# A change to a kernel

A Trainium2 kernel in Tile. Each change is traced through the code before it is run; then its result is given, and at the end why.

## The kernel

This version passes the check below. Parts that the changes do not touch are left out, as marked.

~~~python
from contextlib import ExitStack
from itertools import islice
import concourse.bass as bass
import concourse.tile as tile
from concourse import mybir
from concourse._compat import with_exitstack
from concourse.masks import make_identity
F32 = mybir.dt.float32
BF16 = mybir.dt.bfloat16
I32 = mybir.dt.int32
I8 = mybir.dt.int8
AF = mybir.ActivationFunctionType
ALU = mybir.AluOpType
AX = mybir.AxisListType
PSUM = bass.MemoryType.PSUM
P = 128
N = 384
NT = N // P
F = 1024
KC = F // P
E = 6528
EC = E // P
GROUP = 4
FIRST = 2
HN = N // 2
HK = KC // 2
WARM = 36
LATE = 4
ON_VECTOR = 384
H = 16
D = F // H
I = 352
ICS = [(0, 128), (128, 128), (256, 96)]
EPS = 1e-5
QMAX = 127.0
SCALE = 0.125
NO_EDGE = -8e30
def row_bcast(ap, n):
    return bass.AP(tensor=ap.tensor, offset=ap.offset, ap=[[0, P], [1, n]])
@with_exitstack
def gnn_ffn_kernel(ctx: ExitStack, tc: tile.TileContext, a: dict, out: bass.AP):
    nc = tc.nc
    const = ctx.enter_context(tc.tile_pool(name="const", bufs=1))
    small = ctx.enter_context(tc.tile_pool(name="small", bufs=2))
    act = ctx.enter_context(tc.tile_pool(name="act", bufs=5))
    w = ctx.enter_context(tc.tile_pool(name="w", bufs=8))
    ffn = ctx.enter_context(tc.tile_pool(name="ffn", bufs=1))
    rows_p = ctx.enter_context(tc.tile_pool(name="rows", bufs=3))
    ps_mm = ctx.enter_context(tc.tile_pool(name="ps_mm", bufs=2, space=PSUM))
    ps_tp = ctx.enter_context(tc.tile_pool(name="ps_tp", bufs=2, space=PSUM))
    ctx.enter_context(tc.manual_schedule(engines={mybir.EngineType.PE, mybir.EngineType.SP, mybir.EngineType.Pool}))
    def load_w(name, j):
        wt = w.tile([P, F], F32, name="wt")
        nc.sync.dma_start(wt, a[name][j])
        return wt
    x = act.tile([P, NT, F], F32, name="actT")
    for t in range(NT):
        if t == NT - 1:
            wq_first = [load_w("wq", o) for o in range(FIRST)]
        nc.sync.dma_start(x[:, t, :], a["x"][t * P : (t + 1) * P, :])
    bias_rows = const.tile([5 * KC, P], F32)
    etw = const.tile([P, 4], F32)
    clip = const.tile([P, 2], F32)
    biv_b = const.tile([P, F], F32)
    ident = const.tile([P, P], F32)
    make_identity(nc, ident)
    turned = ctx.enter_context(tc.tile_pool(name="turned", bufs=1))
    ph1_stack = ExitStack()
    ph1 = ph1_stack.enter_context(tc.tile_pool(name="ph1", bufs=2))
    edges_i = ph1.tile([EC, 3, P], I32, name="edges_i", bufs=1)
    nc.gpsimd.dma_start(bias_rows, a["biases"])
    nc.gpsimd.dma_start(etw, row_bcast(a["L0_gnn_edge_type_weights"], 4))
    nc.gpsimd.dma_start(clip[:, 0:1], row_bcast(a["L0_ffn_clip_x"], 1))
    nc.gpsimd.dma_start(clip[:, 1:2], row_bcast(a["L0_ffn_clip_down"], 1))
    for j, name in enumerate(("src", "dst", "edge_type_5")):
        nc.gpsimd.dma_start(edges_i[:, j, :], a[name].rearrange("(c p) -> c p", p=P))
    ahead = ph1.tile([P, GROUP * P], F32, name="ahead", bufs=1)
    nc.gpsimd.iota(ahead, pattern=[[1, GROUP * P]], base=0, channel_multiplier=-1, allow_small_or_imprecise_dtypes=True)
    nowhere = const.tile([P, EC], F32)
    nc.gpsimd.iota(nowhere, pattern=[[P, EC]], base=1 << 20, channel_multiplier=1, allow_small_or_imprecise_dtypes=True)
    quarter_eps = const.tile([P, 1], F32)
    nc.vector.memset(quarter_eps, 0.25 * EPS)
    def rstd_of(rstd, var, name, beside=None):
        u = small.tile([P, 1], F32, name=f"u{name}")
        nc.scalar.activation(u, var, AF.Sqrt, bias=quarter_eps, scale=0.25)
        quarter = small.tile([P, 1], F32, name=f"quarter{name}")
        nc.vector.tensor_scalar(quarter, var, 0.25, 0.25 * EPS, op0=ALU.mult, op1=ALU.add)
        if beside:
            beside()
        r0 = small.tile([P, 1], F32, name=f"r{name}")
        nc.vector.reciprocal(r0, u)
        s1 = small.tile([P, 1], F32, name=f"s{name}")
        nc.vector.scalar_tensor_tensor(s1, r0, quarter, u, op0=ALU.mult, op1=ALU.add)
        nc.vector.reciprocal(rstd, s1)
    def all_max(col, ps_tile, factor=None):
        nc.tensor.transpose(ps_tile, col.to_broadcast([P, P]), ident)
        m = small.tile([P, 1], F32, name="allmax")
        if factor is None:
            nc.vector.tensor_reduce(m, ps_tile, axis=AX.X, op=ALU.max)
        else:
            scaled = small.tile([P, P], F32, name="allscaled", bufs=1)
            nc.vector.tensor_tensor_reduce(
                scaled, ps_tile, factor.to_broadcast([P, P]), 1.0, 0.0, op0=ALU.mult, op1=ALU.max, accum_out=m
            )
        return m
    w_scale = ffn.tile([P, 2, 3], F32)
    wd_scale = ffn.tile([P, KC], F32)
    nc.gpsimd.memset(w_scale, 0.0)
    mask = ffn.tile([P, NT, N], F32)
    sig = ffn.tile([P, 2], F32)
    per_max = ffn.tile([P, 5], F32)
    ident_b = const.tile([P, P], BF16)
    later = ph1.tile([P, GROUP * P], F32, name="later", bufs=1)
    bias = const.tile([P, 5 * KC], F32)
    w8 = const.tile([P, 4], F32)
    def right_sums(src, pool, name, in_place=True):
        b11, b21, b12, b22 = src[:, :HK, :HN], src[:, HK:, :HN], src[:, :HK, HN:], src[:, HK:, HN:]
        new = pool.tile([P, 3 if in_place else 4, HK, HN], F32, name=name, bufs=1)
        t2, t3, t4 = (new[:, j] for j in range(3))
        t1 = b12 if in_place else new[:, 3]
        def steps():
            for o, i0, i1 in ((t3, b22, b12), (t1, b12, b11), (t2, b22, t1), (t4, b21, t2)):
                for k in range(0, HK, 2):
                    nc.vector.tensor_sub(o[:, k : k + 2], i0[:, k : k + 2], i1[:, k : k + 2])
                    yield
        return (b11, b21, b22, t1, t2, t3, t4), steps()
    def left_sums(wa, wb, pool):
        half = HK * P
        s1 = pool.tile([P, half], F32, name="s1")
        s2 = pool.tile([P, half], F32, name="s2")
        def steps():
            nc.vector.tensor_add(s1, wb[:, :half], wb[:, half:])
            yield
            nc.vector.tensor_sub(s2, s1, wa[:, :half])
            yield
            nc.vector.tensor_sub(wb[:, :half], wa[:, :half], wb[:, :half])
            yield
        return (s1, s2), steps()
    freed = []
    def project2(wa, wb, sums, right, da, db, bias_a, bias_b, pool, name, aside=None):
        half = HK * P
        s1, s2 = sums
        b11, b21, b22, t1, t2, t3, t4 = right
        a1, a2, b1, b2 = da[:, :HN], da[:, HN:], db[:, :HN], db[:, HN:]
        def product(left, r):
            z = pool.tile([P, HN], F32, name=name)
            for k in range(HK):
                nc.tensor.matmul(
                    z, left[:, k * P : (k + 1) * P], r[:, k, :], start=(k == 0), stop=(k == HK - 1)
                )
                yield
            return z
        def other():
            if aside:
                aside()
        def add(dst, z, b, with_):
            nc.vector.scalar_tensor_tensor(dst, z, b, with_, op0=ALU.add, op1=ALU.add)
        z = yield from product(wa[:, :half], b11)
# ... lines 159 to 168 left out
        nc.scalar.activation(b2, z, AF.Identity, bias=bias_b)
# ... lines 170 to 181 left out
        yield
    def in_turn(*steps):
        steps = list(steps)
        while steps:
            for s in list(steps):
                try:
                    yield next(s)
                except StopIteration:
                    steps.remove(s)
    def run(steps):
        for _ in steps:
            pass
    xnT = act.tile([P, KC, N], F32, name="actT")
    qT = act.tile([P, KC, N], F32, name="actT")
    kT = act.tile([P, KC, N], F32, name="actT")
    vT = act.tile([P, KC, N], F32, name="actT")
    with ph1_stack:
        key_row_d = tc.dram_tile([1, E], F32, name="key_row_d")
        mask_d = tc.dram_tile([N * N, 1], F32, name="mask_d")
        key_row = ph1.tile([EC, P], F32, name="key_row", bufs=1)
        key_b = []
        def load_keys():
            c0 = len(key_b) * 4 * GROUP
            part = ph1.tile([P, 4 * GROUP * P], F32, name="key_b", bufs=3)
            n = min(4 * GROUP, EC - c0) * P
            nc.gpsimd.dma_start(part[:, :n], row_bcast(key_row_d[:, c0 * P : c0 * P + n], n))
            key_b.append(part)
        ed = const.tile([P, 3, EC], F32)
        key = const.tile([P, EC], F32)
        value = const.tile([P, EC], F32)
        edges_f = ph1.tile([EC, 3, P], F32, name="edges_f", bufs=1)
        ps_p = ph1_stack.enter_context(tc.tile_pool(name="ps_p", bufs=4, space=PSUM))
# ... lines 214 to 216 left out
        root = small.tile([P, 1], F32, name="root")
        nc.vector.memset(root, 1.0)
        nc.scalar.activation(root, root, AF.Sqrt)
        mv1 = small.tile([P, NT, 2], F32, name="mv1")
        rstd1 = small.tile([P, NT], F32, name="rstd1")
        pm_first = [ps_mm.tile([P, N], F32, name="mm") for _ in range(FIRST)]
        def row_stats(t):
            st = small.tile([P, 2, 6], F32, name="st")
            for j in range(2):
                nc.vector.bn_stats(st[:, j, :], x[:, t, j * 512 : (j + 1) * 512])
            nc.vector.bn_aggr(mv1[:, t, :], st.rearrange("p a b -> p (a b)"))
            rstd_of(rstd1[:, t : t + 1], mv1[:, t, 1:2], "1")
        def normalise(t):
            xn = rows_p.tile([P, F], F32, name="row")
            for j in range(2):
                hs = slice(j * 512, (j + 1) * 512)
                nc.vector.tensor_scalar(
                    xn[:, hs], x[:, t, hs], mv1[:, t, 0:1], rstd1[:, t : t + 1], op0=ALU.subtract, op1=ALU.mult
                )
            return xn
        def turn(t, xn, g):
            pt = ps_tp.tile([P, 4, P], F32, name="tp")
            for j in range(4):
                c = 4 * g + j
                nc.tensor.transpose(pt[:, j, :], xn[:, c * P : (c + 1) * P], ident)
            for j in range(0, 4, 2):
                c = 4 * g + j
                nc.scalar.copy(xnT[:, c : c + 2, t * P : (t + 1) * P], pt[:, j : j + 2, :])
        def q_first(o, t, ks=range(KC)):
            ts = slice(t * P, (t + 1) * P)
            for k in ks:
                nc.tensor.matmul(
                    pm_first[o][:, ts], wq_first[o][:, k * P : (k + 1) * P], xnT[:, k, ts],
                    start=(k == 0), stop=(k == KC - 1),
                )
        pt = ps_tp.tile([P, P], F32, name="tp")
        for _ in range(WARM):
            nc.tensor.transpose(pt, ident, ident)
        row_stats(0)
        xn = normalise(0)
# ... lines 257 to 267 left out
        nc.vector.scalar_tensor_tensor(
            key_row, edges_f[:, 0, :], float(N), edges_f[:, 1, :], op0=ALU.mult, op1=ALU.add
        )
        nc.gpsimd.dma_start(key_row_d.rearrange("a (c p) -> (a c) p", p=P), key_row)
        for _ in range(3):
            load_keys()
        nc.gpsimd.memset(mask, NO_EDGE)
        xn = normalise(2)
        q_first(0, 1)
        q_first(1, 1, range(6))
        turn(2, xn, 0)
        q_first(1, 1, range(6, KC))
        turn(2, xn, 1)
        wneg = small.tile([P, 4], F32, name="wneg")
        nc.vector.tensor_scalar(wneg, etw, -1.0, None, op0=ALU.mult)
        wnab = small.tile([P, 4], F32, name="wnab")
        nc.vector.tensor_tensor(wnab, wneg, etw, op=ALU.min)
        wexp = small.tile([P, 4], F32, name="wexp")
        nc.scalar.activation(wexp, wnab, AF.Exp)
        wln = small.tile([P, 4], F32, name="wln")
        nc.scalar.activation(wln, wexp, AF.Ln, bias=1.0)
        pt = ps_tp.tile([P, 512], F32, name="tp")
        nc.tensor.transpose(pt[:, : 5 * KC], bias_rows, ident[: 5 * KC, : 5 * KC])
        wq_next = [load_w("wq", o) for o in (2, 3)]
        sums_next, steps = left_sums(*wq_next, ph1)
        run(steps)
        nc.vector.tensor_copy(bias, pt[:, : 5 * KC])
        x_right, steps = right_sums(xnT, ph1, "x_right", in_place=False)
        run(steps)
        q_first(0, 2)
        nc.scalar.activation(qT[:, 0, :], pm_first[0], AF.Identity, bias=bias[:, 0:1])
        pt = ps_tp.tile([P, 3, EC], F32, name="tp")
        for j in range(3):
            nc.tensor.transpose(pt[:, j, :], edges_f[:, j, :], ident[:EC, :EC])
        nc.vector.tensor_copy(ed, pt)
        q_first(1, 2)
        nc.scalar.activation(qT[:, 1, :], pm_first[1], AF.Identity, bias=bias[:, 1:2])
        nc.vector.scalar_tensor_tensor(key, ed[:, 0, :], float(N), ed[:, 1, :], op0=ALU.mult, op1=ALU.add)
        def tables():
            wpos = small.tile([P, 4], F32, name="wpos")
            nc.vector.tensor_scalar(wpos, etw, 0.0, None, op0=ALU.max)
            nc.vector.tensor_copy(ident_b, ident)
            nc.vector.tensor_scalar(later, ahead, 0.0, None, op0=ALU.is_gt)
            yield
            ty = small.tile([P, EC], F32, name="ty")
            nc.vector.tensor_scalar(ty, ed[:, 2, :], -1.0, None, op0=ALU.add)
            wrap = small.tile([P, EC], F32, name="wrap")
            nc.vector.tensor_scalar(wrap, ty, 0.0, 4.0, op0=ALU.is_lt, op1=ALU.mult)
            yield
            ty1 = small.tile([P, EC], F32, name="ty1")
            nc.vector.tensor_add(ty1, ty, wrap)
            ty2 = small.tile([P, EC], F32, name="ty2")
            nc.vector.tensor_scalar(ty2, ty1, 0.0, 3.0, op0=ALU.max, op1=ALU.min)
            yield
            off = small.tile([P, P], F32, name="off")
            nc.vector.tensor_scalar(off, ident, 0.0, NO_EDGE, op0=ALU.is_equal, op1=ALU.mult)
            wsp = small.tile([P, 4], F32, name="wsp")
            nc.vector.tensor_add(wsp, wpos, wln)
            nc.vector.tensor_scalar(w8, wsp, 1.0 / SCALE, None, op0=ALU.mult)
            yield
            for t in range(NT):
                nc.vector.scalar_tensor_tensor(
                    mask[:, t, t * P : (t + 1) * P], ident, w8[:, 3:4], off, op0=ALU.mult, op1=ALU.add
                )
            yield
            nc.gpsimd.dma_start(mask_d.rearrange("(t p m) a -> p t (m a)", t=NT, p=P), mask)
            nc.vector.tensor_scalar(value, ty2, 0.0, w8[:, 0:1], op0=ALU.is_equal, op1=ALU.mult)
            for k in range(1, 4):
                vk = small.tile([P, EC], F32, name="vk")
                nc.vector.tensor_scalar(vk, ty2, float(k), w8[:, k : k + 1], op0=ALU.is_equal, op1=ALU.mult)
                nc.vector.tensor_add(value, value, vk)
                yield
        dup = const.tile([P, EC], F32)
        place = const.tile([P, EC], I32)
        def mask_groups():
            before = []
            landed = mybir.DependencyInfo(mybir.DependencyClass.Sync, mybir.DependencyReason.DATA)
            for c0 in range(0, EC, GROUP):
                n = min(GROUP, EC - c0)
                k0 = c0 // (4 * GROUP) * (4 * GROUP)
                keys = key_b[c0 // (4 * GROUP)]
                for c in range(c0, c0 + n):
                    left = (c0 + n - c) * P
                    junk = ph1.tile([P, GROUP * P], F32, name="junk")
                    nc.vector.scalar_tensor_tensor(
                        junk[:, :left], keys[:, (c - k0) * P : (c - k0) * P + left], key[:, c : c + 1], later[:, :left],
                        op0=ALU.is_equal, op1=ALU.mult, accum_out=dup[:, c : c + 1],
                    )
                    yield
                cs = slice(c0, c0 + n)
                kept = small.tile([P, n], F32, name="kept")
                nc.vector.scalar_tensor_tensor(kept, dup[:, cs], 0.0, key[:, cs], op0=ALU.is_equal, op1=ALU.mult)
                gone = small.tile([P, n], F32, name="gone")
                nc.vector.scalar_tensor_tensor(gone, dup[:, cs], 0.0, nowhere[:, cs], op0=ALU.is_gt, op1=ALU.mult)
                nc.vector.tensor_add(place[:, cs], kept, gone)
                group = []
                for c in range(c0, c0 + n):
# ... lines 365 to 370 left out
                    for other in before:
                        tc.add_manual_dep(ins.ins, other.ins.name, landed, reason="the last of equal edges wins")
# ... lines 373 to 378 left out
            for other in before:
                tc.add_manual_dep(back.ins, other.ins.name, landed, reason="the mask is whole")
        groups = mask_groups()
        def bias_of(b):
            return bias[:, b * KC : (b + 1) * KC]
        todo = [(name, o) for name in ("wq", "wk", "wv", "wiq") for o in range(0, KC, 2)][FIRST // 2 :]
        todo.append(("wik", 0))
        q2 = act.tile([P, KC, N], F32, name="actT")
# ... lines 387 to 421 left out
    ffn_w = ctx.enter_context(tc.tile_pool(name="ffn_w", bufs=1))
    wgT = ffn_w.tile([P, KC, I], BF16)
    wuT = ffn_w.tile([P, KC, I], BF16)
    wdT = ffn_w.tile([P, 3, F], BF16)
    wd_late = ffn_w.tile([P, LATE, I], BF16)
    v2 = act.tile([P, NT, F], F32, name="actT")
    outT = act.tile([P, KC, N], F32, name="actT")
    def quantise_rows(wn, rows, n, scale, on_scalar=False, wq=None):
        mx = small.tile([P, 1], F32, name="wmx")
        nc.vector.tensor_reduce(mx[:rows], wn[:rows, :n], axis=AX.X, op=ALU.max, apply_absolute_value=True)
        nc.vector.tensor_scalar(scale, mx[:rows], 1.0 / QMAX, None, op0=ALU.mult)
        rs = small.tile([P, 1], F32, name="wrs")
        nc.vector.reciprocal(rs[:rows], scale)
        w8b = rows_p.tile([P, F], I8, name="w8b", bufs=1)
        nc.scalar.activation(w8b[:rows, :n], wn[:rows, :n], AF.Copy, scale=rs[:rows])
        if wq is None:
            wq = rows_p.tile([P, F], BF16, name="wqi", bufs=2)
# ... lines 439 to 446 left out
    def quantising():
        ahead = []
        def load_row():
            name, m, j = units[len(ahead)]
            i0, rows = ICS[j] if m < 2 else (j * P, P)
            wn = rows_p.tile([P, F], F32, name="row")
            nc.sync.dma_start(wn[:rows, : F if m < 2 else I], a[name][i0 : i0 + rows, :])
            ahead.append(wn)
        load_row()
        load_row()
        yield
        for u, (name, m, j) in enumerate(units):
            wn = ahead[u]
            if len(ahead) < len(units):
                load_row()
            if m < 2:
                rows = ICS[j][1]
                quantised.append(quantise_rows(wn, rows, F, w_scale[:rows, m, j : j + 1], on_scalar=u < 3))
            else:
                late = wd_late[:, j - KC + LATE, :] if j >= KC - LATE else None
                quantised.append(quantise_rows(wn, P, I, wd_scale[:, j : j + 1], wq=late))
            yield
    def turning():
        for u, (_, m, j) in enumerate(units[: len(units) - LATE]):
            wq = quantised[u]
            if m < 2:
                i0, rows = ICS[j]
                pt = ps_tp.tile([P, KC, P], BF16, name="tp")
                for k in range(KC):
                    nc.tensor.transpose(pt[:, k, :rows], wq[:rows, k * P : (k + 1) * P], ident_b[:rows, :rows])
                nc.scalar.copy((wgT, wuT)[m][:, :, i0 : i0 + rows], pt[:, :, :rows])
            else:
                pt = ps_tp.tile([P, 3, P], BF16, name="tp")
                for ic, (i0, rows) in enumerate(ICS):
                    nc.tensor.transpose(pt[:rows, ic, :], wq[:, i0 : i0 + rows], ident_b)
                nc.scalar.copy(wdT[:, 0:2, j * P : (j + 1) * P], pt[:, 0:2, :])
                nc.scalar.copy(wdT[:96, 2, j * P : (j + 1) * P], pt[:96, 2, :])
            yield
    prep, turns = quantising(), turning()
    next(prep)
    nc.sync.dma_start(biv_b, row_bcast(a["L0_gnn_biv"], F))
    with ExitStack() as ph:
        at = ph.enter_context(tc.tile_pool(name="at", bufs=4))
        pair_p = ph.enter_context(tc.tile_pool(name="pair", bufs=2))
        ps_sc = ph.enter_context(tc.tile_pool(name="ps_sc", bufs=4, space=PSUM))
        def inner_k(p):
            k2 = pair_p.tile([P, 2, N], F32, name="k2")
            if p == 0:
                (wa, wb), sums = wq_next, sums_next
            else:
                wa, wb = (load_w("wik", p + j) for j in range(2))
                sums, steps = left_sums(wa, wb, turned)
                run(steps)
            b0 = 4 * KC + p
            return k2, project2(
                wa, wb, sums, k_right, k2[:, 0], k2[:, 1], bias[:, b0 : b0 + 1], bias[:, b0 + 1 : b0 + 2],
                ps_mm, "mm",
            )
        def inner_v(c):
            cs = slice(c * 256, (c + 1) * 256)
            wt = []
            for j in range(2):
                wt.append(w.tile([P, F], F32, name="wt"))
                nc.sync.dma_start(
                    wt[j].rearrange("p (k o) -> p k o", k=HK),
                    a["wiv"][j * HK : (j + 1) * HK, :, cs].rearrange("k p o -> p k o"),
                )
            def steps():
                for t in range(NT):
                    pm = ps_mm.tile([P, 256], F32, name="mm")
                    for k in range(KC):
                        k0 = k % HK * 256
                        nc.tensor.matmul(
                            pm, vT[:, k, t * P : (t + 1) * P], wt[k // HK][:, k0 : k0 + 256],
                            start=(k == 0), stop=(k == KC - 1),
                        )
                        if k < KC - 1:
                            yield
                    freed.append(nc.vector.tensor_add(v2[:, t, cs], pm, biv_b[:, cs]).ins)
                    yield
            return steps()
        taken = []
        def scores(q2, k2):
            e = [at.tile([P, NT, N], F32, name="e") for _ in range(2)]
            mn = [small.tile([P, NT], F32, name=f"mn{h}") for h in range(2)]
            sm = [small.tile([P, NT], F32, name=f"sm{h}") for h in range(2)]
            for ts in ((0, 1), (2,)):
                ps = {(t, h): ps_sc.tile([P, N], F32, name="sc") for t in ts for h in range(2)}
                for t in ts:
                    for h in range(2):
                        hs = slice(h * D, (h + 1) * D)
                        nc.tensor.matmul(
                            ps[t, h], q2[hs, t * P : (t + 1) * P], k2[hs, :], start=True, stop=True
                        )
                for t in ts:
                    for h in range(2):
                        s = at.tile([P, N], F32, name="s")
                        taken.append(nc.vector.tensor_tensor_reduce(
                            s, ps[t, h], mask[:, t, :], -SCALE, 3.0e38, op0=ALU.add, op1=ALU.min,
                            accum_out=mn[h][:, t : t + 1],
                        ).ins)
                        nc.scalar.activation(
                            e[h][:, t, :], s, AF.Exp, bias=mn[h][:, t : t + 1], scale=-1.0,
                            accum_out=sm[h][:, t : t + 1],
                        )
                if t < NT - 1:
                    yield e
            for h in range(2):
                rs = small.tile([P, NT], F32, name=f"rs{h}")
                nc.vector.reciprocal(rs, sm[h])
                for t in range(NT):
                    nc.vector.tensor_scalar(e[h][:, t, :], e[h][:, t, :], rs[:, t : t + 1], None, op0=ALU.mult)
            yield e
        def weigh(p, e):
            eT = [[None] * NT for _ in range(2)]
            for m in range(NT):
                for h in range(2):
                    pt = ps_tp.tile([P, N], F32, name="tp")
                    for t in range(NT):
                        nc.tensor.transpose(pt[:, t * P : (t + 1) * P], e[h][:, t, m * P : (m + 1) * P], ident)
                    eT[h][m] = at.tile([P, N], F32, name="eTs", bufs=6)
                    nc.scalar.copy(eT[h][m], pt)
                yield
            pav = ps_sc.tile([P, N], F32, name="sc")
            for m in range(NT):
                for h in range(2):
                    c0 = (2 * p + h) * D
                    nc.tensor.matmul(
                        pav[h * D : (h + 1) * D, :], v2[:, m, c0 : c0 + D], eT[h][m],
                        start=(m == 0), stop=(m == NT - 1),
                    )
            nc.vector.tensor_copy(outT[:, p, :], pav)
            yield
        def out_group(wo, t, g, ks, pm):
            gs = slice(g * 512, (g + 1) * 512)
            for k in ks:
                nc.tensor.matmul(
                    pm, outT[:, k, t * P : (t + 1) * P], wo[k][:, gs], start=(k == 0), stop=(k == KC - 1)
                )
                yield
        def take(steps, n):
            for _ in range(n):
                if next(steps, "end") == "end":
                    return
        NP = H // 2
        k2_next, first = inner_k(0)
        run(first)
        e_before = None
        for p in range(NP):
            if p % 2 == 0:
                k2 = k2_next
            sc = scores(q2[:, p], k2[:, p % 2])
            wg = weigh(p - 1, e_before) if p else iter(())
            if p == NP - 1:
                early = [(t, g, ps_mm.tile([P, 512], F32, name="mm")) for t, g in ((0, 0), (0, 1))]
                fill, n = (s for t, g, pm in early for s in out_group(wo, t, g, range(NP - 2), pm)), 2 * (NP - 2)
            elif p % 2:
                k2_next, fill = inner_k(p + 1)
                n = 7 * HK + 1
            else:
                fill, n = inner_v(p // 2), NT * KC
            if p == NP - 2:
                x = act.tile([P, NT, F], F32, name="actT")
                bo_b = w.tile([P, F], F32, name="wt")
                nc.sync.dma_start(bo_b, row_bcast(a["L0_gnn_bo"], F))
                for t in range(NT):
                    nc.sync.dma_start(x[:, t, :], a["x"][t * P : (t + 1) * P, :])
            done = 0
            def fill_to(sixteenths):
                nonlocal done
                upto = n * sixteenths // 16
                take(fill, upto - done)
                done = upto
            def turn_prepared(at):
                if at in ((12,) if p == 0 else (2,) if p in (1, 3) else (2, 14)):
                    take(turns, 1)
            def quantise_prepared(at):
                if at in ((2, 6, 12) if p == 0 else (2,) if p in (1, 3) else (2, 14)):
                    if p or at == 12:
                        with tc.issue_after(freed[-1] if p and at == 2 else taken[-1]):
                            take(prep, 1)
                    else:
                        take(prep, 1)
            fill_to(3 if p % 2 else 2)
            turn_prepared(2)
            if p == 0:
                quantise_prepared(2)
            next(sc)
            for j, m in enumerate((6, 9, 12)):
                fill_to(m)
                turn_prepared(m)
                quantise_prepared(m)
                if p and m == 6:
                    quantise_prepared(2)
                take(wg, 1)
                if p == NP - 2:
                    for g in range(2):
                        gs = slice(g * 512, (g + 1) * 512)
                        nc.vector.tensor_add(x[:, j, gs], x[:, j, gs], bo_b[:, gs])
            if p == NP - 2:
                wo = [load_w("wo", k) for k in range(KC)]
            fill_to(14)
            turn_prepared(14)
            run(fill)
            e_before = next(sc)
            quantise_prepared(14)
            take(wg, 1)
        wg = weigh(NP - 1, e_before)
        third = (1, 0, ps_sc.tile([P, 512], F32, name="sc"))
        more = out_group(wo, *third[:2], range(NP - 1), third[2])
        take(more, 4)
        for t, g, pm in early:
            run(out_group(wo, t, g, [NP - 2], pm))
        early.append(third)
        for _ in range(NT):
            take(wg, 1)
            take(more, 1)
        run(wg)
        early.append((1, 1, ps_sc.tile([P, 512], F32, name="sc")))
        run(out_group(wo, *early[-1][:2], range(NP - 1), early[-1][2]))
        ctx.enter_context(
            tc.manual_schedule(engines={mybir.EngineType.DVE, mybir.EngineType.Activation})
        )
        xn = act.tile([P, NT, F], F32, name="actT")
        row_max = small.tile([P, NT], F32, name="row_max")
        open_groups = {(t, g): pm for t, g, pm in early}
        def residual(t, c0, width, part, pm, st, hi, before):
            cs = slice(c0, c0 + width)
            nc.vector.tensor_tensor_reduce(
                x[:, t, cs], pm[:, :width], x[:, t, cs], 1.0, before, op0=ALU.add, op1=ALU.max, accum_out=hi
            )
            for c in range(c0, c0 + width, part):
                nc.vector.bn_stats(st[:, c // part, :], x[:, t, c : c + part])
        def least(t, c0, width, lo, before):
            if before is None:
                nc.vector.tensor_reduce(lo, x[:, t, c0 : c0 + width], axis=AX.X, op=ALU.min)
            else:
                part_lo = small.tile([P, 1], F32, name="part_lo")
                nc.vector.tensor_reduce(part_lo, x[:, t, c0 : c0 + width], axis=AX.X, op=ALU.min)
                nc.vector.tensor_tensor(lo, part_lo, before, op=ALU.min)
        def normalise(t, st, row, last_least):
            nc.vector.bn_aggr(row[:, 2::4], st.rearrange("p a b -> p (a b)"))
            mean = row[:, 2:3]
            minus = small.tile([P, 1], F32, name="minus")
            nc.gpsimd.tensor_scalar(minus, mean, -1.0, None, op0=ALU.mult)
            nc.gpsimd.tensor_copy(row[:, 3:4], mean)
            rstd = small.tile([P, 1], F32, name="rstd2")
            rstd_of(rstd, row[:, 6:7], "2", last_least)
            far = small.tile([P, 4], F32, name="far")
# ... lines 696 to 703 left out
        for t in range(NT):
# ... lines 705 to 708 left out
            st = small.tile([P, F // part, 6], F32, name=f"st2_{part}")
            row = small.tile([P, 7], F32, name="row7")
            for g, (c0, width) in enumerate(groups):
                pm = open_groups.get((t, g)) if t < NT - 1 else None
                ks = [NP - 1]
                if pm is None:
                    pool, name = (ps_mm, "mm") if g < 2 else (ps_sc, "sc")
                    pm, ks = pool.tile([P, 512], F32, name=name), range(KC)
# ... lines 717 to 733 left out
    with ExitStack() as ph:
        ff = ph.enter_context(tc.tile_pool(name="ff", bufs=3))
        ps_x = ph.enter_context(tc.tile_pool(name="ps_x", bufs=4, space=PSUM))
        wd_scale_b = ff.tile([P, F], F32, name="wd_scale_b", bufs=1)
        hT = ff.tile([P, 3, N], F32, name="hT", bufs=1)
        nc.gpsimd.memset(hT[:, 2, :], 0.0)
        hmx = small.tile([P, 4], F32, name="hmx")
        nc.gpsimd.memset(hmx, 0.0)
        pt = ps_x.tile([P, 512], F32, name="x")
        xnT = [[None, None] for _ in range(NT)]
        homes = ((ps_tp, "tp"), (ps_x, "x"), (ps_mm, "mm"))
        def turn(t):
            pool, name = homes[t]
            for g in range(2):
                xnT[t][g] = pool.tile([P, 4, P], F32, name=name)
                for j in range(4):
                    c = 4 * g + j
                    nc.tensor.transpose(xnT[t][g][:, j, :], xn[:, t, c * P : (c + 1) * P], ident)
        def turn_late(j):
            pl = ps_x.tile([P, 2, 3, P], BF16, name="x")
            for u in range(2):
                for ic, (i0, rows) in enumerate(ICS):
                    nc.tensor.transpose(pl[:rows, u, ic, :], wd_late[:, j + u, i0 : i0 + rows], ident_b)
            return pl
        def copy_late(j, pl):
            c0 = (KC - LATE + j) * P
            for i0, i1, rows in ((0, 2, P), (2, 3, 96)):
                nc.vector.tensor_copy(
                    wdT[:rows, i0:i1, c0 : c0 + 2 * P].rearrange("p i (u q) -> p i u q", u=2),
                    pl[:rows, :, i0:i1, :].rearrange("p u i q -> p i u q"),
                )
        def keep_turning(n, to):
            for _ in range(n):
                nc.tensor.transpose(to, ident, ident)
# ... lines 768 to 775 left out
        rx = small.tile([P, 1], F32, name="ar0")
# ... lines 777 to 780 left out
        gu_scale = small.tile([P, 2, 3], F32, name="gu_scale")
        nc.gpsimd.tensor_scalar(gu_scale, w_scale, sx, None, op0=ALU.mult)
        x8 = ff.tile([P, KC, N], I8, name="x8", bufs=1)
        xqT = ff.tile([P, KC, N], BF16, name="xqT", bufs=1)
        def part(tile, t, g):
            return tile[:, 4 * g : 4 * g + 4, t * P : (t + 1) * P]
# ... lines 787 to 796 left out
        idle = small.tile([P, 1], F32, name="idle")
        nc.scalar.activation(idle, clip[:, 0:1], AF.Silu)
        for col, ic, c0, width in ((0, 0, 0, N), (1, 1, 0, N), (2, 2, 0, 2 * P), (3, 2, 2 * P, P)):
            i0, rows = ICS[ic]
            cs = slice(c0, c0 + width)
            pg = ps_mm.tile([P, N], F32, name="mm")
            pu = ps_x.tile([P, N], F32, name="x")
# ... lines 804 to 810 left out
            sl = ff.tile([P, N], F32, name="sl")
# ... lines 812 to 818 left out
        for g in range(2):
            pt = ps_tp.tile([P, 4, P], F32, name="tp")
# ... lines 821 to 825 left out
        def residual_first(t, gs, pool, name):
            pa = pool.tile([P, 512], F32, name=name)
            nc.tensor.matmul(pa[:, : gs.stop - gs.start], ident, x[:, t, gs], start=True, stop=False)
            return pa
        with_x[2] = residual_first(1, slice(0, 512), ps_x, "x")
        mx = small.tile([P, 1], F32, name="hmax")
        scaled = small.tile([P, 4], F32, name="hscaled")
# ... lines 833 to 835 left out
        pt = ps_tp.tile([P, P], F32, name="tp")
        sh = all_max(mx, pt)
        rh = small.tile([P, 1], F32, name="ar1")
        nc.vector.reciprocal(rh, sh)
        with_x[4] = residual_first(2, slice(0, 256), ps_tp, "tp")
        h8 = ff.tile([P, 3, N], I8, name="h8", bufs=1)
        hq = ff.tile([P, 3, N], BF16, name="hq", bufs=1)
        def cast(ics, t):
            ts = slice(t * P, (t + 1) * P)
            nc.vector.tensor_copy(hq[:, ics, ts], h8[:, ics, ts])
# ... lines 846 to 855 left out
        for t in range(NT):
            ts = slice(t * P, (t + 1) * P)
            for g in range(2):
                gs = slice(g * 512, (g + 1) * 512)
                pool, name = (ps_mm, "mm") if g == 0 else (ps_x, "x")
                pm = pool.tile([P, 512], F32, name=name)
# ... lines 862 to 865 left out
                y = ff.tile([P, 512], F32, name="y", bufs=6)
# ... lines 867 to 872 left out
        for n, width in ((2, 512), (4, 256)):
            t, ts, gs, y = late[n]
            nc.tensor.matmul(with_x[n][:, :width], ident, y[:, :width], start=False, stop=True)
            z = ff.tile([P, 512], F32, name="z", bufs=2)
            nc.scalar.copy(z[:, :width], with_x[n][:, :width])
            nc.scalar.dma_start(out[ts, gs.start : gs.start + width], z[:, :width])
        for n, c0 in ((5, 0), (4, 256)):
# ... lines 880 to 883 left out
def _out_blocks(w):
    b = w.reshape(KC, P, KC, P)
    return b.transpose(0, 3, 2, 1).reshape(KC, P, F)
def _in_blocks(w):
    return w.T.reshape(KC, P, F)
def kernel(**inputs):
# ... lines 890 to 906 left out
    for name, arr in host.items():
        arr = np.ascontiguousarray(arr)
        arrays[f"in_{name}_dram"] = arr
        aps[name] = nc.dram_tensor(
            f"in_{name}_dram", arr.shape, mybir.dt.from_np(arr.dtype), kind="ExternalInput"
        ).ap()
    out = nc.dram_tensor("out_0_dram", (N, F), F32, kind="ExternalOutput").ap()
# ... lines 914 to 918 left out
~~~

## The check

Each version is built for the chip and then run in the instruction-level simulator with its race detector on. The run must end, and the outputs must be finite and agree with the reference within bounds. A version can fail by a data race, a semaphore race, a deadlock, NaN or inf, wrong values, a read of memory that it has not written, or a refusal by the build. The simulator fills memory that was never written with NaN and refuses most reads of bytes that still belong to an earlier tile. Tile gives a tile its slot at its first write; tiles of one tag take their slots in the order in which the code first writes them, while other ready work may be reordered; a deadlock over slots is found when the kernel is built.

## Change 1, to the kernel above

~~~diff
--- before.py
+++ after.py
@@ -1,5 +1,5 @@
 from contextlib import ExitStack
-from itertools import islice
+from itertools import chain, islice
 import concourse.bass as bass
 import concourse.tile as tile
 from concourse import mybir
@@ -24,7 +24,7 @@
 FIRST = 2
 HN = N // 2
 HK = KC // 2
-WARM = 36
+WARM = 26
 LATE = 4
 ON_VECTOR = 384
 H = 16
@@ -58,22 +58,22 @@
         if t == NT - 1:
             wq_first = [load_w("wq", o) for o in range(FIRST)]
         nc.sync.dma_start(x[:, t, :], a["x"][t * P : (t + 1) * P, :])
-    bias_rows = const.tile([5 * KC, P], F32)
-    etw = const.tile([P, 4], F32)
-    clip = const.tile([P, 2], F32)
-    biv_b = const.tile([P, F], F32)
+    bias_rows = const.tile([6 * KC, P], F32)
+    row = const.tile([1, 6], F32)
+    ones = const.tile([1, P], F32)
     ident = const.tile([P, P], F32)
     make_identity(nc, ident)
     turned = ctx.enter_context(tc.tile_pool(name="turned", bufs=1))
     ph1_stack = ExitStack()
     ph1 = ph1_stack.enter_context(tc.tile_pool(name="ph1", bufs=2))
     edges_i = ph1.tile([EC, 3, P], I32, name="edges_i", bufs=1)
-    nc.gpsimd.dma_start(bias_rows, a["biases"])
-    nc.gpsimd.dma_start(etw, row_bcast(a["L0_gnn_edge_type_weights"], 4))
-    nc.gpsimd.dma_start(clip[:, 0:1], row_bcast(a["L0_ffn_clip_x"], 1))
-    nc.gpsimd.dma_start(clip[:, 1:2], row_bcast(a["L0_ffn_clip_down"], 1))
+    nc.gpsimd.dma_start(bias_rows[: 5 * KC], a["biases"])
+    nc.gpsimd.dma_start(bias_rows[5 * KC :], a["L0_gnn_biv"].rearrange("(c p) -> c p", p=P))
     for j, name in enumerate(("src", "dst", "edge_type_5")):
         nc.gpsimd.dma_start(edges_i[:, j, :], a[name].rearrange("(c p) -> c p", p=P))
+    for c0, n, name in ((0, 4, "L0_gnn_edge_type_weights"), (4, 1, "L0_ffn_clip_x"), (5, 1, "L0_ffn_clip_down")):
+        nc.gpsimd.dma_start(row[:, c0 : c0 + n], a[name].rearrange("(a n) -> a n", a=1))
+    nc.gpsimd.memset(ones, 1.0)
     ahead = ph1.tile([P, GROUP * P], F32, name="ahead", bufs=1)
     nc.gpsimd.iota(ahead, pattern=[[1, GROUP * P]], base=0, channel_multiplier=-1, allow_small_or_imprecise_dtypes=True)
     nowhere = const.tile([P, EC], F32)
@@ -111,7 +111,9 @@
     per_max = ffn.tile([P, 5], F32)
     ident_b = const.tile([P, P], BF16)
     later = ph1.tile([P, GROUP * P], F32, name="later", bufs=1)
-    bias = const.tile([P, 5 * KC], F32)
+    NB = 6 * KC
+    bias = const.tile([P, NB + 6], F32)
+    etw, clip = bias[:, NB : NB + 4], bias[:, NB + 4 : NB + 6]
     w8 = const.tile([P, 4], F32)
     def right_sums(src, pool, name, in_place=True):
         b11, b21, b12, b22 = src[:, :HK, :HN], src[:, HK:, :HN], src[:, :HK, HN:], src[:, HK:, HN:]
@@ -278,6 +280,13 @@
         turn(2, xn, 0)
         q_first(1, 1, range(6, KC))
         turn(2, xn, 1)
+        pt = ps_tp.tile([P, 512], F32, name="tp")
+        nc.tensor.transpose(pt[:, :NB], bias_rows, ident[:NB, :NB])
+        nc.tensor.matmul(pt[:, NB : NB + 6], ones, row, start=True, stop=True)
+        wq_next = [load_w("wq", o) for o in (2, 3)]
+        sums_next, steps = left_sums(*wq_next, ph1)
+        run(steps)
+        nc.vector.tensor_copy(bias, pt[:, : NB + 6])
         wneg = small.tile([P, 4], F32, name="wneg")
         nc.vector.tensor_scalar(wneg, etw, -1.0, None, op0=ALU.mult)
         wnab = small.tile([P, 4], F32, name="wnab")
@@ -286,12 +295,6 @@
         nc.scalar.activation(wexp, wnab, AF.Exp)
         wln = small.tile([P, 4], F32, name="wln")
         nc.scalar.activation(wln, wexp, AF.Ln, bias=1.0)
-        pt = ps_tp.tile([P, 512], F32, name="tp")
-        nc.tensor.transpose(pt[:, : 5 * KC], bias_rows, ident[: 5 * KC, : 5 * KC])
-        wq_next = [load_w("wq", o) for o in (2, 3)]
-        sums_next, steps = left_sums(*wq_next, ph1)
-        run(steps)
-        nc.vector.tensor_copy(bias, pt[:, : 5 * KC])
         x_right, steps = right_sums(xnT, ph1, "x_right", in_place=False)
         run(steps)
         q_first(0, 2)
@@ -309,17 +312,17 @@
             nc.vector.tensor_copy(ident_b, ident)
             nc.vector.tensor_scalar(later, ahead, 0.0, None, op0=ALU.is_gt)
             yield
-            ty = small.tile([P, EC], F32, name="ty")
+            ty = ph1.tile([P, EC], F32, name="ty", bufs=1)
             nc.vector.tensor_scalar(ty, ed[:, 2, :], -1.0, None, op0=ALU.add)
-            wrap = small.tile([P, EC], F32, name="wrap")
+            wrap = ph1.tile([P, EC], F32, name="wrap", bufs=1)
             nc.vector.tensor_scalar(wrap, ty, 0.0, 4.0, op0=ALU.is_lt, op1=ALU.mult)
             yield
-            ty1 = small.tile([P, EC], F32, name="ty1")
+            ty1 = ph1.tile([P, EC], F32, name="ty1", bufs=1)
             nc.vector.tensor_add(ty1, ty, wrap)
-            ty2 = small.tile([P, EC], F32, name="ty2")
+            ty2 = ph1.tile([P, EC], F32, name="ty2", bufs=1)
             nc.vector.tensor_scalar(ty2, ty1, 0.0, 3.0, op0=ALU.max, op1=ALU.min)
             yield
-            off = small.tile([P, P], F32, name="off")
+            off = ph1.tile([P, P], F32, name="off", bufs=1)
             nc.vector.tensor_scalar(off, ident, 0.0, NO_EDGE, op0=ALU.is_equal, op1=ALU.mult)
             wsp = small.tile([P, 4], F32, name="wsp")
             nc.vector.tensor_add(wsp, wpos, wln)
@@ -484,10 +487,10 @@
             yield
     prep, turns = quantising(), turning()
     next(prep)
-    nc.sync.dma_start(biv_b, row_bcast(a["L0_gnn_biv"], F))
     with ExitStack() as ph:
         at = ph.enter_context(tc.tile_pool(name="at", bufs=4))
         pair_p = ph.enter_context(tc.tile_pool(name="pair", bufs=2))
+        vs = ph.enter_context(tc.tile_pool(name="vs", bufs=1))
         ps_sc = ph.enter_context(tc.tile_pool(name="ps_sc", bufs=4, space=PSUM))
         def inner_k(p):
             k2 = pair_p.tile([P, 2, N], F32, name="k2")
@@ -502,7 +505,15 @@
                 wa, wb, sums, k_right, k2[:, 0], k2[:, 1], bias[:, b0 : b0 + 1], bias[:, b0 + 1 : b0 + 2],
                 ps_mm, "mm",
             )
-        def inner_v(c):
+        v_left = vs.tile([P, 3, HK, P], F32, name="v_left")
+        def v_left_sums():
+            a11, a12, a21, a22 = (vT[:, k0 : k0 + HK, t * P : (t + 1) * P] for t in range(2) for k0 in (0, HK))
+            s1, s2, s4 = (v_left[:, j] for j in range(3))
+            nc.vector.tensor_add(s1, a21, a22)
+            nc.vector.tensor_sub(s2, s1, a11)
+            nc.vector.tensor_sub(s4, a12, s2)
+            nc.vector.tensor_sub(a21, a11, a21)
+        def load_v(c):
             cs = slice(c * 256, (c + 1) * 256)
             wt = []
             for j in range(2):
@@ -511,20 +522,63 @@
                     wt[j].rearrange("p (k o) -> p k o", k=HK),
                     a["wiv"][j * HK : (j + 1) * HK, :, cs].rearrange("k p o -> p k o"),
                 )
-            def steps():
-                for t in range(NT):
-                    pm = ps_mm.tile([P, 256], F32, name="mm")
-                    for k in range(KC):
-                        k0 = k % HK * 256
-                        nc.tensor.matmul(
-                            pm, vT[:, k, t * P : (t + 1) * P], wt[k // HK][:, k0 : k0 + 256],
-                            start=(k == 0), stop=(k == KC - 1),
-                        )
-                        if k < KC - 1:
+            return [x.rearrange("p (k o) -> p k o", k=HK) for x in wt]
+        def v_right_sums(wt):
+            b12, b21, b22 = wt[0][:, :, P:], wt[1][:, :, :P], wt[1][:, :, P:]
+            new = vs.tile([P, 4, HK, P], F32, name="v_right")
+            t1, t2, t3, t4 = (new[:, j] for j in range(4))
+            nc.vector.tensor_sub(t1, b12, wt[0][:, :, :P])
+            nc.vector.tensor_sub(t2, b22, t1)
+            nc.vector.tensor_sub(t3, b22, b12)
+            nc.vector.tensor_sub(t4, b21, t2)
+            return t1, t2, t3, t4
+        def inner_v(c, wt, sums=None):
+            c0 = c * 256
+            def plain(t):
+                pm = ps_mm.tile([P, 256], F32, name="mm")
+                for k in range(KC):
+                    nc.tensor.matmul(
+                        pm, vT[:, k, t * P : (t + 1) * P], wt[k // HK][:, k % HK, :],
+                        start=(k == 0), stop=(k == KC - 1),
+                    )
+                    if k < KC - 1:
+                        yield
+                freed.append(nc.vector.tensor_copy(v2[:, t, c0 : c0 + 256], pm).ins)
+                yield
+            def seven():
+                a11, a12, s3, a22 = (vT[:, k0 : k0 + HK, t * P : (t + 1) * P] for t in range(2) for k0 in (0, HK))
+                s1, s2, s4 = (v_left[:, j] for j in range(3))
+                b11, b21, b22 = wt[0][:, :, :P], wt[1][:, :, :P], wt[1][:, :, P:]
+                t1, t2, t3, t4 = sums
+                (a1, a2), (b1, b2) = (
+                    (v2[:, t, c0 : c0 + P], v2[:, t, c0 + P : c0 + 2 * P]) for t in range(2)
+                )
+                def products(*factors):
+                    z = ps_mm.tile([P, 2, P], F32, name="mm")
+                    for j, (left, right) in enumerate(factors):
+                        for k in range(HK):
+                            nc.tensor.matmul(
+                                z[:, j, :], left[:, k, :], right[:, k, :], start=(k == 0), stop=(k == HK - 1)
+                            )
                             yield
-                    freed.append(nc.vector.tensor_add(v2[:, t, cs], pm, biv_b[:, cs]).ins)
-                    yield
-            return steps()
+                    return [z[:, j, :] for j in range(2)]
+                z1, z2 = yield from products((a11, b11), (a12, b21))
+                nc.scalar.copy(a2, z1)
+                nc.vector.tensor_add(a1, z2, a2)
+                z1, z2 = yield from products((s2, t2), (s1, t1))
+                nc.vector.tensor_add(b1, z1, a2)
+                nc.scalar.copy(b2, z2)
+                nc.vector.tensor_add(a2, z2, b1)
+                z1, z2 = yield from products((s3, t3), (s4, b22))
+                nc.vector.tensor_add(b1, z1, b1)
+                nc.vector.tensor_add(b2, b2, b1)
+                nc.vector.tensor_add(a2, z2, a2)
+                z1, _ = yield from products((a22, t4))
+                nc.vector.tensor_add(b1, z1, b1)
+                yield
+            if sums is None:
+                return (s for t in (1, 0, 2) for s in plain(t))
+            return chain(plain(NT - 1), seven())
         taken = []
         def scores(q2, k2):
             e = [at.tile([P, NT, N], F32, name="e") for _ in range(2)]
@@ -557,6 +611,7 @@
                 for t in range(NT):
                     nc.vector.tensor_scalar(e[h][:, t, :], e[h][:, t, :], rs[:, t : t + 1], None, op0=ALU.mult)
             yield e
+        copied = []
         def weigh(p, e):
             eT = [[None] * NT for _ in range(2)]
             for m in range(NT):
@@ -575,7 +630,7 @@
                         pav[h * D : (h + 1) * D, :], v2[:, m, c0 : c0 + D], eT[h][m],
                         start=(m == 0), stop=(m == NT - 1),
                     )
-            nc.vector.tensor_copy(outT[:, p, :], pav)
+            copied.append(nc.vector.tensor_scalar(outT[:, p, :], pav, bias[:, 5 * KC + p : 5 * KC + p + 1], None, op0=ALU.add).ins)
             yield
         def out_group(wo, t, g, ks, pm):
             gs = slice(g * 512, (g + 1) * 512)
@@ -604,7 +659,14 @@
                 k2_next, fill = inner_k(p + 1)
                 n = 7 * HK + 1
             else:
-                fill, n = inner_v(p // 2), NT * KC
+                if p:
+                    with tc.issue_after(taken[-1]):
+                        fill = inner_v(p // 2, v_next, v_right_sums(v_next))
+                else:
+                    fill = inner_v(0, load_v(0))
+                n = 7 * HK + 1 + KC if p else NT * KC
+            if p % 2 and p < NP - 1:
+                v_next = load_v(p // 2 + 1)
             if p == NP - 2:
                 x = act.tile([P, NT, F], F32, name="actT")
                 bo_b = w.tile([P, F], F32, name="wt")
@@ -623,7 +685,7 @@
             def quantise_prepared(at):
                 if at in ((2, 6, 12) if p == 0 else (2,) if p in (1, 3) else (2, 14)):
                     if p or at == 12:
-                        with tc.issue_after(freed[-1] if p and at == 2 else taken[-1]):
+                        with tc.issue_after(taken[-1] if not p else freed[-1] if at == 2 else copied[-1]):
                             take(prep, 1)
                     else:
                         take(prep, 1)
@@ -648,9 +710,12 @@
             fill_to(14)
             turn_prepared(14)
             run(fill)
+            if p == 0:
+                with tc.issue_after(taken[-1]):
+                    v_left_sums()
             e_before = next(sc)
+            take(wg, 1)
             quantise_prepared(14)
-            take(wg, 1)
         wg = weigh(NP - 1, e_before)
         third = (1, 0, ps_sc.tile([P, 512], F32, name="sc"))
         more = out_group(wo, *third[:2], range(NP - 1), third[2])
~~~

### Trace

1. Hunks in order.
 - `chain` imported; `WARM` 36 to 26 (warming transposes in one `tp` tile).
 - `bias_rows` becomes [48,128]; `row` [1,6] and `ones` [1,128] are new; `biv_b` goes; five Pool DMAs and a memset replace the old ones.
 - `bias` becomes [128,54]; `etw` and `clip` become views of columns 48..53.
 - The `tp` tile for biases moves before `wneg` and gains a K=1 matmul.
 - `ty`, `wrap`, `ty1`, `ty2`, `off` move from `small` to `ph1`, one slot each.
 - The `biv_b` load goes; pool `vs` comes with `v_left` (6 KiB) and `v_right` (8 KiB).
 - `inner_v` splits into `load_v`, `v_right_sums`, `plain`, `seven`.
 - `weigh` adds `bias` in its evacuation and records `copied`; the loop loads `v_next` ahead and changes `issue_after` anchors.

2. Bias tile. Are all 54 columns written before the copy? `nc.tensor.transpose(pt[:, :NB], bias_rows, ident[:NB, :NB])` gives 0..47 from rows 0..39 (`biases`) and 40..47 (`biv`), all loaded by DMA. The matmul has lhsT `ones` [1,128] and rhs `row` [1,6], giving 48..53. `row` columns 0:4, 4:5 and 5:6 come from three DMAs. The two PE writes share a bank, but the second's `start=True` clears status bits and not data, as the Trainium skill says of PSUM, and nothing accumulates afterwards. Both operands start at partition 0, so they are not different row tiles. Complete.

3. Is `etw` read before `bias` exists? `wneg` and `wnab` now follow `nc.vector.tensor_copy(bias, pt[:, : NB + 6])`, and `wpos` and the `Silu` read of `clip` come later still. Tile tracks these as ordinary reads of `bias`. The host shapes behind the three `rearrange` calls are in left-out lines of `kernel`; `row_bcast` reads those arrays flat, which does not settle their rank.

4. Moved scratch. `tables()` is a single generator, so each tag is written once; `ty2` is last read in the `vk` loop. Its driver is left out, but `value` feeds the mask scatter in `ph1`. One slot is enough for one tile.

5. Softmax bias. Formerly v2 = V + b; now `outT[:, p, :]` gets `pav` + `bias[:, 40 + p]`. Rows of `e` are multiplied by the reciprocal of their sum, so weights sum to one and the b term is unchanged. Partition h*64+d of pair p is feature 128p+64h+d, and column 40+p holds biv[128p + partition]. They match. The op is a VectorE read of one PSUM tensor with an SBUF pointer scalar, which is legal.

6. Seven products, by algebra. A is t=0,1 against k halves; B is k halves against 128-column halves. S1=A21+A22, S2=S1-A11, S4=A12-S2, S3=A11-A21 in place. T1=B12-B11, T2=B22-T1, T3=B22-B12, T4=B21-T2.
 - First pair: a2=A11B11; a1=A12B21+a2=C11.
 - Second: b1=S2T2+a2=U2; b2=S1T1; a2=b2's product+U2=U4.
 - Third: b1=S3T3+U2=U3; b2=S1T1+U3=C22; a2=S4B22+U4=C12.
 - Last: b1=A22T4+U3=C21, the sign being right since T4 is negated.
 The right blocks land in `v2`.

7. Is in-place S3 seen by a plain product? `v_left_sums()` is traced at p=0 after `run(fill)`, hence after all three `plain` passes of group 0, and Tile orders the overwrite behind those PE reads. From p=2 onward `plain(NT - 1)` reads only t=2, while `seven` reads a11, a12, s3 and a22. `tensor_sub(a21, a11, a21)` follows the read in S1. No stale read.

8. PSUM in `products`. z is [128,2,128] fp32, 1 KiB in one bank. Half 0 is finished before half 1's `start=True`, so the cleared bits harm nothing. In the second pair ScalarE copies z2 while VectorE adds z1: same bank, and the Trainium skill says reads against reads raise a collision too. Both touch one tile, and Tile serializes two engines on the same bank of a tensor. In the last call only half 0 is written and `_` is not read. Closed.

9. Counts. `plain` yields 7+1=8; `seven` yields 8+8+8+4+1=29; together 37 = `7 * HK + 1 + KC`. At p=2, `fill_to(2)` takes 4, and `fill_to(6)` reaches 13, so `plain` has appended to `freed` before `quantise_prepared(2)`. p=0 still has 24. `run(fill)` drains the rest.

10. Can `copied[-1]` be empty? `weigh` has four steps: three takes in the j loop and one at the end, now before `quantise_prepared(14)`. At p=1 the fourth fills `copied`; the anchor is first used at p=2, because p=0 and p=1 exclude 14. Non-empty. The held VectorE work depends on PE work traced earlier, and its result is wanted by later `turns`, so no cycle forms.

11. `v_next`: p=1,3,5 load groups 1,2,3, used at p=2,4,6. Each odd p takes two `wik` tiles then two `wiv`; with eight slots, tiles eight back are four pairs old. At p=6 `bo_b` takes one and `wo` eight; the last must wait for group 3's tiles. Their readers are `v_right_sums`, traced at the top of p=6, and the remaining `fill`, neither of which needs `wo`. SP has no `load_row` after the `wo` loads. `v_right` has one slot: p=4's first write waits for p=2's final product, which precedes it on PE. No deadlock.

12. Space in the attention phase, bytes: act 61440, w 32768, rows 17408, ffn about 4736, ffn_w 20224, const about 3700, at 33792, pair 6144, vs 14336: 194548. `turned` shows s1 and s2, 4096; if `k_right` also sits there with three sums, 9216 more: 207860. Against about 208 KiB that leaves about 5,000 for `small`. About 45 printed tags at two 32-byte slots give 2880, plus wider `vk`, `st` tiles and the 512-byte `allscaled`: near 4000. It fits by about 1 KiB, but `turned` is partly left out. Freed were 4096 from `biv_b` and roughly 2.8 KiB from `small`; the net growth is about 7.5 KiB. This remains the thinnest margin, not a demonstrated refusal.

13. Weighing. Values, bank use, slot order and anchors all close on printed lines. Remaining doubts are SBUF space and the rank of host arrays. The riskiest new access is the in-place write `nc.vector.tensor_sub(a21, a11, a21)`, closed by its trace position after `run(fill)` and by `plain(NT - 1)` being the only later plain pass. The forecast is a pass, with a build refusal over space as the runner-up.

Verdict before the run: it passes the check (chance of passing: 78 in 100).

### Result

The version passed the check.

## Why change 1 passed

A near version read memory that it had not written, or went out of bounds:

~~~text
RuntimeError: Attempt to read data for sbuf tensor bias_127 (id: 25) accessed memory that's uninitialized
~~~

From that version to this one (the hunks that bear on the fault; 11 others are left out):

~~~diff
--- before.py
+++ after.py
@@ -281,4 +281,11 @@
         q_first(1, 1, range(6, KC))
         turn(2, xn, 1)
+        pt = ps_tp.tile([P, 512], F32, name="tp")
+        nc.tensor.transpose(pt[:, :NB], bias_rows, ident[:NB, :NB])
+        nc.tensor.matmul(pt[:, NB : NB + 6], ones, row, start=True, stop=True)
+        wq_next = [load_w("wq", o) for o in (2, 3)]
+        sums_next, steps = left_sums(*wq_next, ph1)
+        run(steps)
+        nc.vector.tensor_copy(bias, pt[:, : NB + 6])
         wneg = small.tile([P, 4], F32, name="wneg")
         nc.vector.tensor_scalar(wneg, etw, -1.0, None, op0=ALU.mult)
@@ -289,11 +296,4 @@
         wln = small.tile([P, 4], F32, name="wln")
         nc.scalar.activation(wln, wexp, AF.Ln, bias=1.0)
-        pt = ps_tp.tile([P, 512], F32, name="tp")
-        nc.tensor.transpose(pt[:, :NB], bias_rows, ident[:NB, :NB])
-        nc.tensor.matmul(pt[:, NB : NB + 6], ones, row, start=True, stop=True)
-        wq_next = [load_w("wq", o) for o in (2, 3)]
-        sums_next, steps = left_sums(*wq_next, ph1)
-        run(steps)
-        nc.vector.tensor_copy(bias, pt[:, : NB + 6])
         x_right, steps = right_sums(xnT, ph1, "x_right", in_place=False)
         run(steps)
~~~

The easiest place to break is `etw`, which is now only a view: `etw, clip = bias[:, NB : NB + 4], bias[:, NB + 4 : NB + 6]`. No DMA fills it. Its bytes come from `nc.tensor.matmul(pt[:, NB : NB + 6], ones, row, start=True, stop=True)` and then `nc.vector.tensor_copy(bias, pt[:, : NB + 6])`. In this version that copy stands before `nc.vector.tensor_scalar(wneg, etw, -1.0, None, op0=ALU.mult)`, so Tile's tracking gives the read a writer to wait for.

The near version had the views and the matmul already, but the block with the copy stood after `wln`. `wneg` and `wnab` then read `bias` before any instruction had written it, and Tile orders accesses as traced, so a later write can only wait for those reads. The message, "sbuf tensor bias_127 ... uninitialized", names the tensor but not the reading instruction; `wneg` is the likely reader, being the first to take `etw`. Moving the block up removes that. The deciding rule, that a read needs an earlier traced write, follows from the code's order, Tile's access tracking and the message.

The added inner-value products hold by algebra, and `v_left_sums()` overwrites `a21` only after `run(fill)` has traced group 0's plain products.

On a chip. No chip run of this version is shown, and a pass in the simulator leaves that open.

The trace in hindsight. Step 3 decided it: it quotes the `bias` copy and notes that `wneg`, `wnab`, `wpos` and `clip` follow. Step 11, "the last must wait for group 3's tiles", is incomplete: eight `wo` tiles fill all eight slots, so `wo[7]` also needs `bo_b` released; its readers, the `x` additions, are traced before `wo`. Step 12's terms recount; const is 3872 bytes when padded to 32, and net growth comes to 7968 bytes. The pass settles that space suffices for the build and that the host arrays accept the `rearrange` calls. Steps 3, 4 and 12 touched left-out lines and said so. Step 13 ranks the in-place `a21` write as riskiest, although step 3's place was where the near version failed.

To carry over. When a separately loaded tile becomes a view of a tile filled later by a copy, find the first reader of every view and check that the copy is traced before it.
